# A change to a kernel

A Trainium2 kernel in raw Bass. Each change is traced through the code before it is run; then its result is given, and at the end why.

## The inputs

From the reference program:

~~~python
kernel_name = 'mk_perceiver_d2_seqx_r2_b53e89'
~~~

The reference program's inputs, by name, type and shape:

~~~text
x: float32 [32, 32, 512]
ctx_1024: float32 [32, 257, 512]
L0_attn_w_qkv: float32 [1536, 512]
L0_attn_w_proj: float32 [512, 512]
L0_attn_q_norm_w: float32 [32]
L0_attn_k_norm_w: float32 [32]
L0_ffn_gate_w: float32 [512, 32]
L0_ffn_gate_b: float32 [32]
L0_ffn_w1: float32 [32, 512, 2048]
L0_ffn_b1: float32 [32, 2048]
L0_ffn_w2: float32 [32, 2048, 512]
L0_ffn_b2: float32 [32, 512]
L1_xattn_Wq: float32 [512, 512]
L1_xattn_bq: float32 [512]
L1_xattn_Wk: float32 [512, 512]
L1_xattn_bk: float32 [512]
L1_xattn_Wv: float32 [512, 512]
L1_xattn_bv: float32 [512]
L1_xattn_Wo: float32 [512, 512]
L1_xattn_bo: float32 [512]
L1_attn_norm_g: float32 [512]
L1_attn_norm_b: float32 [512]
L1_attn_qw: float32 [512, 512]
L1_attn_kw: float32 [512, 512]
L1_attn_vw: float32 [512, 512]
L1_attn_ow: float32 [512, 512]
L1_attn_ob: float32 [512]
L1_attn_ffn_norm_g: float32 [512]
L1_attn_ffn_norm_b: float32 [512]
L1_attn_w1: float32 [1024, 512]
L1_attn_b1: float32 [1024]
L1_attn_w2: float32 [512, 1024]
L1_attn_b2: float32 [512]
L1_ffn_w_freq_real: float32 [512, 512]
L1_ffn_w_freq_imag: float32 [512, 512]
L1_ffn_bias: float32 [512]
~~~

## The kernel

This version passes the check below. Parts that the changes do not touch are left out, as marked.

~~~python
import numpy as np
from contextlib import ExitStack
import concourse.bass as bass
from concourse import mybir
B, T, D = 32, 32, 512
S = 257
P = 128
NT = B * T // P
HD = D // 2 + 1
NB = P // T
H, DH = 16, 32
HG, HQ = 4, 4
KD = D // P
SC = 128
SJ = 3
SL = S - 2 * SC
E, F = 32, 2048
CAP = 77
CAPP = 96
ST = 3
# ... lines 21 to 30 left out
class Steps:
    def __init__(self, eng, sem):
        self.eng, self.sem, self.base, self.per, self.i, self.k = eng, sem, 0, 0, None, 0
# ... lines 34 to 40 left out
    def step(self, ins):
        ins.then_inc(self.sem, 1)
        self.k += 1
        at = self.base + self.k
        self.eng.wait_ge(self.sem, at if self.i is None else self.i * self.per + at)
def run(stage):
    for _ in stage:
        pass
def interleave(order, **stages):
    for key in order:
        if key in stages:
            next(stages[key], None)
    for key, stage in stages.items():
        for _ in stage:
            raise AssertionError(f"a piece of {key} is left")
def perceiver_kernel(nc, x, ctx, ctxT, wqkv0T, wproj0T, qkw, qkw_sw, cosT, sinS, gate_w, gate_b,
# ... lines 57 to 60 left out
    HB = 4
    with ExitStack() as st:
        def sem(name):
            return st.enter_context(nc.semaphore(name))
        WORDS = 53160
        arena = st.enter_context(nc.sbuf_tensor("arena", [P, WORDS], fp32))
        ps = st.enter_context(nc.psum_tensor("ps", [P, 8, 512], fp32))
# ... lines 68 to 82 left out
            def take(self, *dims):
                n = int(np.prod(dims))
                assert self.at + n <= self.end, (dims, self.at + n - self.end)
                self.at += n
                return view(self.at - n, *dims)
        keep = Region(0, WORDS)
        x_sb = keep.take(NT, D)
        xhat = keep.take(NT, D)
        M_sb = keep.take(KD, D)
        id_sb, tri_sb, ones_sb, gones_sb = (keep.take(P) for _ in range(4))
# ... lines 93 to 95 left out
        wts = keep.take(2, NT)
# ... lines 97 to 117 left out
        W = Region(work_off, work_size)
        ctxT_sb = W.take(NB, KD, S)
        zeros = W.take(4, D)
        rA = Region(ring_off[0][0], 2 * RW)
        g_sb, hA, hTA = rA.take(S), rA.take(S), rA.take(SJ, P)
        qkn, ropeA, ropeB, qkr, sq = (rA.take(2 * H, DH) for _ in range(5))
        ms, rs = rA.take(2 * H), rA.take(2 * H)
        xn0, xnT0, xn1 = rA.take(D), rA.take(KD, P), rA.take(D)
        qT = rA.take(HG, P)
        Kbd = rA.take(NB, HG, P)
        vA = rA.take(D)
        sA, pA, pT = rA.take(H, T), rA.take(H, T), rA.take(H, T)
# ... lines 130 to 136 left out
        ATr, ATi, tmpM = rM.take(KD, D), rM.take(KD, D), rM.take(2, HD)
        W = Region(work_off, work_size)
        prob, t_a, t_b, oh1, oh2, cnt = (W.take(NT, E) for _ in range(6))
        off_sb = W.take(NT, E)
# ... lines 141 to 147 stand in the diff
            b2_sb.append(W.take(D))
            xeT.append(W.take(KD, CAPP))
            y_sb.append(W.take(D))
        rH = Region(NT * D, NT * D)
        h_sb, yp_sb = rH.take(ST, D), rH.take(ST, D)
        yg = view(ring_off[1][0], 2 * NT, D)
        rC = Region(ring_off[0][0], RW)
        WkT_sb, WvT_sb, WqT_sb, WoT_sb = (rC.take(KD, D) for _ in range(4))
        rC = Region(ring_off[0][1], RW)
        wqkv1_sb, ow_sb = rC.take(KD, 3 * D), rC.take(KD, D)
        rC = Region(ring_off[1][0], RW)
# ... lines 159 to 167 stand in the diff
        gs, gvar = W.take(2 * H), W.take(H)
        gm, g2, grs = (W.take(H) for _ in range(3))
        ssq, nrm = W.take(2), W.take(2)
        rC = Region(ring_off[1][1], RW)
        v_c, P_c, PT_c, kT_c = rC.take(2, D), rC.take(HG, S + 1), rC.take(2, HG * P), rC.take(KD, S)
        qT_c = rC.take(KD, P)
        qT_n = rC.take(KD, P)
        last_p, lastX_c, vlast_c = rC.take(HQ, NB), rC.take(HG, P), rC.take(HG, P)
        same_b, zero_c = rC.take(NB), rC.take(P)
        clast, clastT, vlast_all = rC.take(D), rC.take(KD, B), rC.take(D)
        mxc, nmx, smc, rsc = (rC.take(HG) for _ in range(4))
# ... lines 179 to 181 left out
        r1, t1, x2 = (rC.take(D) for _ in range(3))
# ... lines 183 to 186 left out
        consts_in, x_in, dft_in, wA_in, wC_in, b1_in = (sem(n) for n in (
            "consts_in", "x_in", "dft_in", "wA_in", "wC_in", "b1_in"))
        x0_in, id_in = sem("x0_in"), sem("id_in")
        pads_zero, zeros_set, xe_zeroed, half_set = (sem(n) for n in ("pads_zero", "zeros_set", "xe_zeroed", "half_set"))
        dve_step = sem("dve_step")
        at_ps, at_tmp, at_sb, m_ps, m_tmp, m_sb = (sem(n) for n in (
            "at_ps", "at_tmp", "at_sb", "m_ps", "m_tmp", "m_sb"))
        ln_stats, ln_rstd, xn_rdy, xT_ps, xT_rdy = ([sem(f"{n}{a}") for a in range(3)] for n in (
            "ln_stats", "ln_rstd", "xn_rdy", "xT_ps", "xT_rdy"))
        ctxT_in, ctx_in = sem("ctxT_in"), sem("ctx_in")
        x1_ps, g_rdy, hA_rdy, hTA_ps, hTA_rdy, gated_ps = (sem(n) for n in (
            "x1_ps", "g_rdy", "hA_rdy", "hTA_ps", "hTA_rdy", "gated_ps"))
        qkv_ps, sq_rdy, vA_rdy, ms_rdy, rs_rdy, qkr_rdy = (sem(n) for n in (
            "qkv_ps", "sq_rdy", "vA_rdy", "ms_rdy", "rs_rdy", "qkr_rdy"))
        qkT_ps, qkT_rdy, s_ps, sA_rdy, pA_rdy, PTb_rdy, oTA_ps, oTA_rdy, proj_ps, gate_ps, lg_rdy, bd_zero = (sem(n) for n in (
            "qkT_ps", "qkT_rdy", "s_ps", "sA_rdy", "pA_rdy", "PTb_rdy", "oTA_ps", "oTA_rdy", "proj_ps", "gate_ps", "lg_rdy", "bd_zero"))
        pr_sub, pr_exp, oh_rdy, cnt_ps, idx_rdy, scattered = (sem(n) for n in (
            "pr_sub", "pr_exp", "oh_rdy", "cnt_ps", "idx_rdy", "scattered"))
        w1_in, w2_in, b2_in, xe_in, y_stored = ([sem(f"{n}{s}") for s in range(2)] for n in (
            "w1_in", "w2_in", "b2_in", "xe_in", "y_stored"))
        xeT_ps, xeT_rdy, h_ps, h_out, hT_ps, hb_rdy, hT_rdy, y_ps, yp_out, fold_ps, y_rdy, fold_set = (sem(n) for n in (
# ... lines 208 to 214 stand in the diff
                             "v_ps", "v_ev", "pt_ps", "pt_ev", "pv_ps", "oT_c"))
        clast_in, clT_ps, clT_rdy, vlast_ps, vlast_rdy, vlast_out, vlast_in, vlast_zero, last_ps, lastX_rdy = (
            sem(n) for n in ("clast_in", "clT_ps", "clT_rdy", "vlast_ps", "vlast_rdy", "vlast_out", "vlast_in",
                             "vlast_zero", "last_ps", "lastX_rdy"))
        wo_ps, gs_rdy, gst_ps, gv_rdy, grs_rdy = (sem(n) for n in (
            "wo_ps", "gs_rdy", "gst_ps", "gv_rdy", "grs_rdy"))
        qkv1_ps, ssq_rdy, ssc_rdy, nrm_rdy, v1_rdy, q1_rdy, k1_rdy, qkT1_ps, qkT1_rdy, st_ps, PTd_rdy = (
            sem(n) for n in ("qkv1_ps", "ssq_rdy", "ssc_rdy", "nrm_rdy", "v1_rdy", "q1_rdy", "k1_rdy",
                             "qkT1_ps", "qkT1_rdy", "st_ps", "PTd_rdy"))
        oT1_ps, oT1_rdy, ow_ps, f1_ps, f1_rdy, f2_ps, spec_ps, out_rdy, stored = (sem(n) for n in (
# ... lines 225 to 231 stand in the diff
                  "ct" "ccth" "ccth" "cth" "c"
                  "ct" "cct" "cct" "ct" "c"
                  "ct" "cct" "ccc" "ct")
        NV = 2
        NXT = 2 * KD + 1
        def v_before(i, b): return NV * (NB * i + b)
        def v_after(i, b): return NV * (NB * i + (b + 1))
        def bS(q): return q
        def bV(n): return n
# ... lines 241 to 244 left out
        def rows(ap):
            return ap.rearrange("(k p) n -> p k n", p=P)
        def wait(eng, s, value):
            if not (isinstance(value, int) and value <= 0):
                eng.wait_ge(s, value)
        def first_at(eng, i, tile, s, value):
            if isinstance(i, int) and i == tile:
                eng.wait_ge(s, value)
        def phase_a(eng, gated, scored, attended, routed, spectral, my, per):
            run(gated(0))
            interleave(PLAN_A, a=scored(0), g=gated(1))
            interleave(PLAN_A, a=scored(1), g=gated(2), z=attended(0))
            with eng.Fori(2, NT - 1) as i:
                if my is not None:
                    my.loop(i, per, 2)
                interleave(PLAN_A, a=scored(i), g=gated(i + 1), z=attended(i - 1), w=routed(i - 2))
            if my is not None:
                my.leave(NT - 1)
            interleave(PLAN_A, a=scored(NT - 1), z=attended(NT - 2), w=routed(NT - 3))
            interleave("zwwmzzm", z=attended(NT - 1), w=routed(NT - 2), m=spectral)
# ... lines 265 to 273 stand in the diff
                interleave(PLAN_C, c=cross(i, True), t=tail(i - 1), h=head(i + 1))
            if my is not None:
                my.leave(NT - 1)
            interleave(PLAN_C, c=cross(NT - 1, False), t=tail(NT - 2))
            run(tail(NT - 1))
        block = st.enter_context(nc.Block())
        @block.sync
        def _(sp):
            sp.dma_start(x_sb[:, 0, :], x[0:P, :]).then_inc(x0_in, 16)
            sp.dma_start(id_sb, ident).then_inc(id_in, 16)
# ... lines 284 to 287 left out
            def load_ctx(i):
                sp.dma_start(ctx_sb.rearrange("p b j d -> p b (j d)"),
                             ctx[bass.ts(i, NB), 0:2 * SC, :].rearrange("b (p j) d -> p b (j d)", j=2)
                             ).then_inc(ctx_in, 16)
                sp.dma_start(ctxL_sb[0:SL, :, :], ctx[bass.ts(i, NB), 2 * SC:S, :].rearrange("b s d -> s b d")
# ... lines 293 to 295 left out
            for dst, src in ((wqkv0_sb, rows(wqkv0T)), (cos_sb, cosT), (sin_sb, sinS),
                             (qkw_sb, qkw.partition_broadcast(P)), (qkws_sb, qkw_sw.partition_broadcast(P)),
                             (wproj0_sb, rows(wproj0T))):
                sp.dma_start(dst, src).then_inc(wA_in, 16)
            sp.dma_start(x_sb[:, 1:NT, :], x[P:, :].rearrange("(i p) d -> p i d", p=P)).then_inc(x_in, 16)
# ... lines 301 to 306 left out
            for dst, src in ((causal_sb, causal), (gw_sb, rows(gate_w)), (gb_sb, gate_b.partition_broadcast(P)),
# ... lines 308 to 317 left out
            for dst, src in ((Wr_sb, Wr), (C_sb, dftC), (Wi_sb, Wi), (S_sb, dftS)):
                sp.dma_start(dst, rows(src)).then_inc(dft_in, 16)
            def load_w1(e, s):
                wait(sp, h_ps, ST * (e - 1))
                sp.dma_start(w1_sb[s], rows(w1[e])).then_inc(w1_in[s], 16)
            def load_w2(e, s):
                wait(sp, y_ps, ST * (e - 1))
                sp.dma_start(w2_sb[s].rearrange("p (n c) d -> p n (c d)", n=HB),
                             w2[e].rearrange("(n p c) d -> p n (c d)", n=HB, c=HB)).then_inc(w2_in[s], 16)
# ... lines 327 to 342 left out
            load_w2(E - 1, 1)
            def load_c(sm, *pairs):
                for dst, src in pairs:
# ... lines 346 to 368 stand in the diff
                    sp.dma_start(vlast_c[q * NB:(q + 1) * NB, :, q4[q]], rows4[:, :, q, :]).then_inc(vlast_in, 16)
            sp.wait_ge(vlast_rdy, 1)
            sp.dma_start(xe_dram[0:B, :], vlast_all[0:B, :]).then_inc(vlast_out, 16)
# ... lines 372 to 374 left out
            def tile_c(i, more):
                for b in range(2, NB):
                    sp.wait_ge(v_ps, v_after(i, b - 2))
                    load_ctxc(NB * i + b, b % 2)
                if more:
                    for b in range(2):
                        sp.wait_ge(v_ps, v_after(i, b + 2))
                        load_ctxc(NB * i + (NB + b), b)
                    sp.wait_ge(pv_ps, i + 1)
                    load_vlast(i + 1)
            def store(i):
                sp.wait_ge(out_rdy, i + 1)
# ... lines 387 to 392 stand in the diff
            tile_c(NT - 1, False)
            store(NT - 2)
            store(NT - 1)
            sp.wait_ge(stored, 16 * NT)
        @block.gpsimd
        def _(pool):
# ... lines 399 to 443 left out
            def store_y(e, s, more):
                pool.wait_ge(y_rdy, e + 1)
                pool.dma_start(y_dram[bass.ts(e, CAP), :], y_sb[s][0:CAP, :]).then_inc(y_stored[s], 16)
# ... lines 447 to 455 left out
            for s in range(2):
                pool.wait_ge(y_stored[s], 16 * (E // 2))
            for i in range(NT):
                for k in range(2):
# ... lines 460 to 462 left out
                    ).then_inc(gathered if i else gathered0, 16)
            def head(i):
                norm_root(0, NT + i)
                yield
                yield
                yield
            def cross(i, more):
                for _ in range(7 * NB):
                    yield
            def tail(i):
# ... lines 473 to 493 left out
        def _(act):
# ... lines 495 to 504 left out
            def spectral_chunk(m):
                for half in range(2):
# ... lines 507 to 510 left out
                    act.activation(tmpM[:, half, :], ps[:, 2 * half + 1, 0:HD], ACT.Copy).then_inc(at_tmp, 1)
# ... lines 512 to 516 left out
            def gated(i):
# ... lines 518 to 521 left out
                act.activation(g_sb, ps[:, 1, 0:S], ACT.Gelu_apprx_tanh).then_inc(g_rdy, 1)
# ... lines 523 to 526 left out
                act.activation(hTA[0:SL, 2, :], ps[0:SL, 0, 2 * P:3 * P], ACT.Copy).then_inc(hTA_rdy, 1)
# ... lines 528 to 531 left out
            def scored(i):
# ... lines 533 to 538 left out
                act.activation(vA, ps[:, 6, :], ACT.Copy).then_inc(vA_rdy, 1)
# ... lines 540 to 550 left out
            def attended(i):
# ... lines 552 to 555 left out
                act.activation(oTA, ps[:, 7, :].rearrange("p (k t) -> p k t", k=KD), ACT.Copy).then_inc(oTA_rdy, 1)
# ... lines 557 to 577 left out
            def rows_out(e, s):
                act.wait_ge(xeT_ps, e + 1)
                act.activation(xeT[s][:, :, 0:CAP], ps[:, 7, 0:KD * CAP].rearrange("p (k c) -> p k c", k=KD),
                               ACT.Copy).then_inc(xeT_rdy, 1)
            def hidden_out(e):
                for t in range(ST):
                    act.wait_ge(h_ps, ST * e + (t + 1))
                    act.activation(h_sb[:, t, :], ps[:, t, :], ACT.Copy).then_inc(h_out, 1)
            def gelu_out(e, s):
                for t in range(ST):
                    act.wait_ge(hb_rdy, ST * e + (t + 1))
# ... lines 589 to 600 left out
            def head(i):
                yield
                xT_out(0, NT + i, 6)
                yield
                yield
            def keys_out(bb):
                for m in range(KD):
                    act.wait_ge(k_ps, KD * bb + (m + 1))
                    act.activation(kT_c[:, m, :], ps[:, bK(m), 0:S], ACT.Identity,
                                   bias=bk_sb[:, m:m + 1], scale=1.0).then_inc(k_ev, 1)
                    if m == 1:
                        yield
            def cross(i, more):
                for b in range(NB):
                    bb = NB * i + b
                    for g in range(HG):
                        act.wait_ge(nmx_rdy, HG * bb + (g + 1))
                        act.activation(P_c[:, g, 0:S], ps[:, bS(g), 0:S], ACT.Exp, bias=nmx[:, g:g + 1],
                                       scale=SCALE, accum_out=smc[:, g:g + 1]).then_inc(exp_c, 1)
                    yield
                    yield
                    yield
                    for j in range(2):
                        act.wait_ge(pt_ps, 2 * bb + (j + 1))
                        act.activation(PT_c[:, j, :], ps[:, bT(j), :], ACT.Copy).then_inc(pt_ev, 1)
                    yield
                    if b < NB - 1 or more:
                        yield from keys_out(bb + 1)
                    else:
                        yield
                    yield
# ... lines 632 to 637 stand in the diff
                yield
                xT_out(1, 3 * i + NT, 5, gng_sb, gnb_sb)
                yield
                act.wait_ge(qkv1_ps, i + 1)
# ... lines 642 to 644 left out
                act.activation(v1, ps[:, 5, :], ACT.Copy).then_inc(v1_rdy, 1)
                act.wait_ge(nrm_rdy, i + 1)
                act.activation(qk1[:, 0, :], ps[:, 6, :], ACT.Copy, scale=nrm[:, 0:1]).then_inc(q1_rdy, 1)
                yield
                act.wait_ge(qkT1_ps, i + 1)
                act.activation(kT1, ps[:, 7, :].rearrange("p (k t) -> p k t", k=KD), ACT.Copy
                               ).then_inc(qkT1_rdy, 1)
                for q in range(HQ):
                    act.activation(Qbd1[q4[q], :, :, q4[q]],
                                   ps[q4[q], 6, :].rearrange("p (g b t) -> p b g t", g=HG, b=NB), ACT.Copy
# ... lines 655 to 658 left out
                act.activation(oT1, ps[:, 7, :], ACT.Copy).then_inc(oT1_rdy, 1)
# ... lines 660 to 670 left out
                yield
                xT_out(1, 3 * i + (NT + 2), 5)
                yield
                yield
# ... lines 675 to 684 stand in the diff
            TT, TS, STT = dve.tensor_tensor, dve.tensor_scalar, dve.scalar_tensor_tensor
            def bc(ap, *shape):
                return ap.broadcast_to(list(shape))
            def layer_norm(a, src, dst, n, done=None):
# ... lines 689 to 691 left out
                my.step(dve.bn_aggr(mv, stats))
                TS(veps, mv[:, 1:2], LN_EPS, None, ALU.add).then_inc(ln_stats[a], 1)
                dve.wait_ge(ln_rstd[a], n + 1)
                ins = TS(dst, src, mv[:, 0:1], rstd, ALU.subtract, ALU.mult)
                if done is None:
                    my.step(ins)
                else:
                    ins.then_inc(done, 1)
            my.step(dve.memset(PTb, 0.0))
            dve.memset(Kbd, 0.0).then_inc(bd_zero, 1)
            def tile_of(a, i):
                if isinstance(i, int):
                    return a[:, i, :]
                return a[:, bass.ds(i, 1), :].rearrange("p a d -> p (a d)")
            def gated(i):
                xt = tile_of(x_sb, i)
                first_at(dve, i, 1, x_in, 16)
# ... lines 709 to 712 left out
                TT(hA, g_sb, ps[:, 1, 0:S], ALU.mult).then_inc(hA_rdy, 1)
# ... lines 714 to 716 left out
                TT(xt, xt, ps[:, 2, :], ALU.add)
# ... lines 718 to 720 left out
            def scored(i):
# ... lines 722 to 729 left out
                TS(ms, ms, 1.0 / DH, RMS_EPS, ALU.mult, ALU.add).then_inc(ms_rdy, 1)
# ... lines 731 to 742 left out
                TT(qkr, ropeA, ropeB, ALU.add).then_inc(qkr_rdy, 1)
# ... lines 744 to 746 left out
            def attended(i):
# ... lines 748 to 753 left out
                TT(sA, sA, bc(mxA.unsqueeze(2), P, H, T), ALU.subtract).then_inc(sA_rdy, 1)
# ... lines 755 to 768 left out
            def routed(i):
                yield
                dve.wait_ge(gate_ps, i + 1)
                TT(tile_of(lg, i), ps[:, 7, 0:E], gb_sb, ALU.add).then_inc(lg_rdy, 1)
                yield
            def mirrored(dst, plain, other, done):
                scale = 1.0 if done is at_sb else 1.0 / D
                STT(dst[:, 0:HD], plain[:, 0:HD], scale, other[:, 0:HD], ALU.mult, ALU.add).then_inc(done, 1)
                STT(dst[:, HD:D], plain[:, HD - 2:0:-1], scale, other[:, HD - 2:0:-1],
                    ALU.mult, ALU.subtract).then_inc(done, 1)
            def spectral_chunk(m):
# ... lines 780 to 782 left out
                STT(ATi[:, m, 0:HD], tmpM[:, 1, :], -1.0, ps[:, 2, 0:HD], ALU.mult, ALU.add).then_inc(at_sb, 1)
                STT(ATi[:, m, HD:D], tmpM[:, 1, HD - 2:0:-1], -1.0, ps[:, 2, HD - 2:0:-1],
                    ALU.mult, ALU.subtract).then_inc(at_sb, 1)
# ... lines 786 to 812 left out
            TT(t_a, oh1, oh2, ALU.add).then_inc(oh_rdy, 1)
# ... lines 814 to 824 left out
            TT(fold_sb, fold_sb, id_sb[:, q4[3]], ALU.add).then_inc(fold_set, 1)
# ... lines 826 to 849 left out
            def parts_out(e, t):
                dve.wait_ge(y_ps, ST * e + (t + 1))
                dve.tensor_copy(yp_sb[:, t, :], ps[:, ST + t, :]).then_inc(yp_out, 1)
            def biased(e, s):
                b = b1_cen[:, :, e, :] if isinstance(e, int) else (
                    b1_cen[:, :, bass.ds(e, 1), :].rearrange("p c a n -> p (c a) n"))
                for t in range(ST):
                    dve.wait_ge(hT_ps, ST * e + (t + 1))
                    TT(hT[s][:, t].rearrange("p c (n u) -> p c n u", n=HB),
                       ps[:, t, :].rearrange("p (c n u) -> p c n u", c=HB, n=HB),
                       bc(b.unsqueeze(3), P, HB, HB, T), ALU.add).then_inc(hb_rdy, 1)
            def result_out(e, s, i):
                dve.wait_ge(fold_ps, e + 1)
                dve.wait_ge(b2_in[s], 16 * i + 16)
                wait(dve, y_stored[s], 16 * i)
                TT(y_sb[s][0:CAP, :], ps[0:CAP, 6, :], b2_sb[s][0:CAP, :], ALU.add).then_inc(y_rdy, 1)
            def expert(e, s, i):
                first = isinstance(e, int) and e == 0
                if not first:
                    if not (isinstance(e, int) and e == 1):
# ... lines 870 to 879 left out
                    expert(2 * i + s, s, i)
            result_out(E - 2, 0, E // 2 - 1)
            for t in range(ST):
# ... lines 883 to 900 stand in the diff
                step(TT(t1, src, src, ALU.mult))
                step(dve.reduce_sum(gs[:, 0:H], src.rearrange("p (g c) -> p g c", g=H), AX.X))
                dve.reduce_sum(gs[:, H:2 * H], t1.rearrange("p (g c) -> p g c", g=H), AX.X).then_inc(gs_rdy, 1)
            def group_norm(src, n, bank):
                dve.wait_ge(gst_ps, n + 1)
                step(dve.tensor_copy(gm, ps[:, bank, 0:H]))
                step(TT(g2, gm, gm, ALU.mult))
                step(TT(gvar, ps[:, bank, H:2 * H], g2, ALU.subtract))
                TS(gvar, gvar, 0.0, GN_EPS, ALU.max, ALU.add).then_inc(gv_rdy, 1)
                step(TT(t1.rearrange("p (g c) -> p g c", g=H), src.rearrange("p (g c) -> p g c", g=H),
                        bc(gm.unsqueeze(2), P, H, DH), ALU.subtract))
                dve.wait_ge(grs_rdy, n + 1)
                TT(xn.rearrange("p (g c) -> p g c", g=H), t1.rearrange("p (g c) -> p g c", g=H),
                   bc(grs.unsqueeze(2), P, H, DH), ALU.mult).then_inc(xn_rdy[1], 1)
# ... lines 915 to 920 stand in the diff
                        ALU.add))
# ... lines 922 to 927 stand in the diff
                    for g in range(HG):
                        dve.wait_ge(sc_ps, HG * bb + (g + 1))
                        step(dve.reduce_max(mxc[:, g:g + 1], ps[:, bS(g), 0:S], AX.X))
                        TS(nmx[:, g:g + 1], mxc[:, g:g + 1], -SCALE, None, ALU.mult).then_inc(nmx_rdy, 1)
                    dve.wait_ge(exp_c, HG * bb + HG)
                    step(dve.reciprocal(rsc, smc))
                    TT(last_p[:, :, b:b + 1], P_c[:, :, S - 1:S], rsc.unsqueeze(2), ALU.mult).then_inc(pn_rdy, 1)
                    for g in range(HG):
                        TS(P_c[:, g, 0:2 * P], P_c[:, g, 0:2 * P], rsc[:, g:g + 1], None, ALU.mult
# ... lines 937 to 944 stand in the diff
                    if b == NB - 1:
                        dve.wait_ge(last_ps, i + 1)
                        TT(lastX_c[0:NL].rearrange("p g (b t) -> p g b t", b=NB),
                           bc(ps[0:NL, bLast, 0:P].rearrange("p (g t) -> p g t", g=HG).unsqueeze(2), NL, HG, NB, T),
                           bc(same_b[0:NL].unsqueeze(1).unsqueeze(3), NL, HG, NB, T), ALU.mult).then_inc(lastX_rdy, 1)
                    yield
                    yield
                    yield
                    yield
            def decayed(i):
                dve.wait_ge(st_ps, i + 1)
                for b in range(NB):
                    STT(PTd[q4[b], :, q4[b]], ps[q4[b], 5, :].rearrange("p (h t) -> p h t", h=H), SCALE,
                        decay_sb[q4[b]], ALU.mult, ALU.mult).then_inc(PTd_rdy, 1)
            def tail(i):
                xt = tile_of(x_sb, i)
                dve.wait_ge(wo_ps, i + 1)
                step(TT(t1, ps[:, 6, :], bo_sb, ALU.add))
                TT(xt, xt, t1, ALU.add)
# ... lines 964 to 972 left out
                TS(qk1[:, 1, :], ps[:, 7, :], nrm[:, 1:2], None, ALU.mult).then_inc(k1_rdy, 1)
# ... lines 974 to 979 left out
                step(TT(t1, ps[:, 5, :], ob_sb, ALU.add))
                step(TT(x2, r1, t1, ALU.add))
# ... lines 982 to 988 left out
                step(TT(t1, ps[:, 7, :], fb2_sb, ALU.add))
                step(TT(t1, t1, x2, ALU.add))
                TT(xt, xt, t1, ALU.add)
                layer_norm(1, xt, xn, 2 * i + (NT + 1), xn_rdy[1])
                yield
                yield
                dve.wait_ge(spec_ps, i + 1)
                step(TT(x2, ps[:, 7, :], fbias_sb, ALU.add))
# ... lines 997 to 1011 stand in the diff
                for n, (lhsT, rhs) in enumerate(pairs):
                    ins = pe.matmul(dst, lhsT, rhs, start=(n == 0), stop=(n == len(pairs) - 1))
                if last is not None:
                    ins.then_inc(last, 1)
            def chunk(k):
                return slice(k * P, (k + 1) * P)
            def transposes(a, src, n, bank):
                pe.wait_ge(xn_rdy[a], n + 1)
                for k in range(KD):
                    ins = pe.transpose(ps[:, bank, chunk(k)], src[:, chunk(k)], id_sb)
                ins.then_inc(xT_ps[a], 1)
            def product(bank, pairs, last=None):
                group(ps[:, bank, 0:HD], [(a[:, k, cs], f[:, k, :]) for a, cs, f in pairs for k in range(KD)], last)
            def spectral_chunk(m):
                for half, (f0, f1) in enumerate(((C_sb, S_sb), (S_sb, C_sb))):
# ... lines 1027 to 1029 left out
                    product(2 * half, [(Wr_sb, chunk(m), f0)])
                    product(2 * half + 1, [(Wi_sb, chunk(m), f1)], at_ps)
# ... lines 1032 to 1038 left out
            def gated(i):
                yield
                pe.wait_ge(xn_rdy[0], i + 1)
                for k in range(KD):
                    ins = pe.transpose(ps[:, 0, chunk(k)], xn0[:, k:D:KD], id_sb)
# ... lines 1044 to 1061 left out
                for j in range(SJ):
                    r = SC if j < 2 else SL
                    for b in range(NB):
                        keys = ctx_sb[:, b, j, :] if j < 2 else ctxL_sb[0:SL, b, :]
# ... lines 1066 to 1147 left out
            def hidden(e, s, i, t):
# ... lines 1149 to 1151 left out
                wait(pe, hb_rdy, ST * e + (t + 1 - ST))
# ... lines 1153 to 1157 left out
            def turned(e):
                for t in range(ST):
                    pe.wait_ge(h_out, ST * e + (t + 1))
# ... lines 1161 to 1163 left out
            def result(e, s, i, t):
                if t == 0:
                    pe.wait_ge(w2_in[s], 16 * i + 16)
                pe.wait_ge(hT_rdy, ST * e + (t + 1))
                wait(pe, yp_out, ST * e + (t + 1 - ST))
                for c in range(HB):
                    for n in range(HB):
                        ins = pe.matmul(ps[q4[n], ST + t, :], hT[s][:, t, c, q4[n]], w2_sb[s][:, n * HB + c, :],
                                        start=(c == 0), stop=(c == HB - 1))
                ins.then_inc(y_ps, 1)
            def folded(e):
                pe.wait_ge(yp_out, ST * e + ST)
                wait(pe, y_rdy, e)
                for t in range(ST):
                    ins = pe.matmul(ps[q4[t], 6, :], fold_sb, yp_sb[:, t, :], start=True, stop=True)
                ins.then_inc(fold_ps, 1)
            def expert(e, s, i, last=False):
                first, second = (isinstance(e, int) and e == n for n in range(2))
                ip = i if s == 1 else i - 1
                hidden(e, s, i, 0)
                if not (first or second):
                    folded(e - 2)
# ... lines 1186 to 1202 left out
                    expert(2 * i + s, s, i)
            expert(E - 2, 0, E // 2 - 1)
            expert(E - 1, 1, E // 2 - 1, True)
            result(E - 1, 1, E // 2 - 1, 0)
# ... lines 1207 to 1213 stand in the diff
                yield
                pe.wait_ge(xT_rdy[0], NT + i + 1)
                for m in range(KD):
                    group(ps[:, 6, chunk(m)], [(WqT_sb[:, k, chunk(m)], xnT[:, k, :]) for k in range(KD)],
                          q_ps if m == KD - 1 else None)
                yield
            def keys(i, b, before):
                pe.wait_ge(ctxc_in[b % 2], 32 * i + 16 * (b // 2 + 1))
                for m in range(KD):
                    if before is not None:
                        ib, bp = before
                        if m < 2:
                            pe.wait_ge(v_ev, v_before(ib, bp) + (m + 1))
                            if m == bLast and bp == NB - 1:
                                pe.wait_ge(lastX_rdy, ib + 1)
                        else:
                            pe.wait_ge(pt_ev, 2 * (NB * ib + bp) + (m - 1))
                    group(ps[:, bK(m), 0:S],
                          [(WkT_sb[:, k, chunk(m)], ctxT_c[:, k, (b % 2) * S:(b % 2 + 1) * S]) for k in range(KD)],
# ... lines 1233 to 1245 stand in the diff
                                            start=True, stop=True)
                        ins.then_inc(sc_ps, 1)
                    yield
                    for n in range(NV):
# ... lines 1250 to 1259 stand in the diff
                        for q in range(HQ):
                            ins = pe.transpose(ps[:, bT(j), chunk(q)], P_c[:, q, j * P:(j + 1) * P], id_sb)
                        ins.then_inc(pt_ps, 1)
                    if b == NB - 1:
                        pe.wait_ge(v_ev, v_before(i, b) + NV)
                        pe.transpose(ps[0:NL, bLast, 0:P], last_p.rearrange("p q b -> p (q b)"), id_sb
                                     ).then_inc(last_ps, 1)
                    yield
                    if b < NB - 1:
                        yield from keys(i, b + 1, (i, b))
                    elif more:
                        yield from keys(i + 1, 0, (i, b))
# ... lines 1272 to 1274 left out
                    pe.wait_ge(pt_ev, 2 * bb + 2)
                    pe.wait_ge(v_ev, v_before(i, b) + NV)
                    if b == 0:
                        pe.wait_ge(vlast_in, 16 * HQ * (i + 1))
                    for g in range(HG):
                        if g == HG - 1 and (b < NB - 1 or more):
                            pe.wait_ge(k_ev, KD * bb + 2 * KD)
                            if b == NB - 1:
                                pe.wait_ge(Qbd_rdy, i + 2)
                        for j in range(2):
                            for q in range(HQ):
                                h = HQ * g + q
                                pe.matmul(ps[q4[q], bPV, g * P + b * T:g * P + (b + 1) * T],
                                          v_c[:, j, h * DH:(h + 1) * DH],
                                          PT_c[:, j, q * P + g * T:q * P + (g + 1) * T],
                                          start=False, stop=False)
                    if b == NB - 1:
                        if not more:
                            pe.wait_ge(lastX_rdy, i + 1)
                        for g in range(HG):
                            for q in range(HQ):
                                ins = pe.matmul(ps[q4[q], bPV, chunk(g)], vlast_c[0:NL, g, q4[q]],
# ... lines 1297 to 1302 left out
            def tail(i):
# ... lines 1304 to 1324 left out
                for g in range(HG):
                    for b in range(NB):
                        ins = pe.matmul(ps[q4[b], 5, chunk(g)], kT1[:, g, q4[b]], Qbd1[:, b, g, :],
# ... lines 1328 to 1331 left out
                for g in range(HG):
                    for q in range(HQ):
                        h = HQ * g + q
                        ins = pe.matmul(ps[q4[q], 7, chunk(g)], v1[:, h * DH:(h + 1) * DH], PTd[:, h, :],
# ... lines 1336 to 1339 left out
                group(ps[:, 5, :], [(oT1[:, chunk(k)], ow_sb[:, k, :]) for k in range(KD)], ow_ps)
# ... lines 1341 to 1346 left out
                pe.wait_ge(wF_in, 16 * WF)
                for f in range(FT2):
                    group(ps[:, 5 + f // 4, chunk(f % 4)],
                          [(fw1_sb[:, k, chunk(f)], xnT[:, k, :]) for k in range(KD)],
                          f1_ps if f % 4 == 3 else None)
                yield
                for f in range(FT2):
                    pe.wait_ge(f1_rdy, FT2 * i + (f + 1))
                    ins = pe.matmul(ps[:, 7, :], hT2[:, f, :], fw2_sb[:, f, :], start=(f == 0), stop=(f == FT2 - 1))
                ins.then_inc(f2_ps, 1)
                yield
                transposes(1, xn, 3 * i + (NT + 2), 5)
                yield
# ... lines 1360 to 1376 stand in the diff
    ang = 2.0 * np.pi * ((n[:, None] * n[None, :]) % D) / D
    c["dftC"] = np.cos(ang).astype(np.float32)[:, 0:HD]
    c["dftS"] = np.sin(ang).astype(np.float32)[:, 0:HD]
    c["ident"] = np.eye(P, dtype=np.float32)
# ... lines 1381 to 1383 left out
    c["gones"] = ((p[:, None] // T == p[None, :] // T) / float(T * D // H)).astype(np.float32)
    t = np.arange(T)
# ... lines 1386 to 1393 left out
    dec = np.zeros((T, H, T), np.float32)
# ... lines 1395 to 1399 left out
def columns(v):
    return v.reshape(-1, P).T
def kernel(**inputs):
# ... lines 1403 to 1407 left out
    ctx = a["ctx_1024"]
    laid = {
        "x": a["x"].reshape(B * T, D),
        "ctx": ctx,
        "ctxT": ctx.transpose(0, 2, 1).reshape(B, KD, P, S),
# ... lines 1413 to 1439 left out
~~~

## The check

Each version is built for the chip and then run in the instruction-level simulator with its race detector on. The run must end, and the outputs must be finite and agree with the reference within bounds. A version can fail by a data race, a semaphore race, a deadlock, NaN or inf, wrong values, a read of memory that it has not written, or a refusal by the build. The simulator fills memory that was never written with NaN and refuses most reads of bytes that still belong to an earlier tile.

## Change 1, to the kernel above

~~~diff
--- before.py
+++ after.py
@@ -141,7 +141,8 @@
         pm1, pm2, rv1, rv2 = (W.take(NT) for _ in range(4))
         kk, pos, val, gidx, sidx = (W.take(2, NT) for _ in range(5))
         W = Region(work_off, work_size)
-        h0, xe0, xe1, h1 = W.take(ST, HB, HB * T), W.take(D), W.take(D), W.take(ST, HB, HB * T)
+        h0, xe0, xe1, _, h1 = (W.take(ST, HB, HB * T), W.take(D), W.take(D), W.take(2 * KD),
+                               W.take(ST, HB, HB * T))
         hT, xe_sb = [h0, h1], [xe0, xe1]
         b2_sb, xeT, y_sb = [], [], []
         for _ in range(2):
@@ -159,9 +160,10 @@
         fw1_sb, fw2_sb = rC.take(KD, F2), rC.take(FT2, D)
         W = Region(work_off, work_size)
         ctxT_c = W.take(KD, 2 * S)
+        bv_sb = W.take(D)
         PTd = W.take(H, P)
         Qbd1 = PTd.rearrange("p (b g) t -> p b g t", b=NB)
-        bv_sb, bo_sb, ob_sb, fb2_sb, fbias_sb = (W.take(D) for _ in range(5))
+        bo_sb, ob_sb, fb2_sb, fbias_sb = (W.take(D) for _ in range(4))
         decay_sb = W.take(H, T)
         gng_sb, gnb_sb, fng_sb, fnb_sb = (W.take(KD) for _ in range(4))
         fb1_sb = W.take(FT2)
@@ -208,7 +210,8 @@
             "xeT_ps", "xeT_rdy", "h_ps", "h_out", "hT_ps", "hb_rdy", "hT_rdy", "y_ps", "yp_out", "fold_ps", "y_rdy",
             "fold_set"))
         b1_ps = sem("b1_ps")
-        gathered, gathered0, moe_added, wK_in, wF_in = (sem(n) for n in ("gathered", "gathered0", "moe_added", "wK_in", "wF_in"))
+        gathered, gathered0, moe_added, wK_in, wV_in, wF_in = (sem(n) for n in (
+            "gathered", "gathered0", "moe_added", "wK_in", "wV_in", "wF_in"))
         ctxc_in = [sem(f"ctxc_in{s}") for s in range(2)]
         q_ps, Qbd_rdy, k_ps, k_ev, sc_ps, nmx_rdy, exp_c, pn_rdy, v_ps, v_ev, pt_ps, pt_ev, pv_ps, oT_c = (
             sem(n) for n in ("q_ps", "Qbd_rdy", "k_ps", "k_ev", "sc_ps", "nmx_rdy", "exp_c", "pn_rdy",
@@ -225,7 +228,7 @@
             "oT1_ps", "oT1_rdy", "ow_ps", "f1_ps", "f1_rdy", "f2_ps", "spec_ps", "out_rdy", "stored"))
         SCALE = DH ** -0.5
         N_CONST = 7
-        WA, WK, WC, WF = 6, 3, 16, 2
+        WA, WK, WV, WC, WF = 6, 3, 3, 13, 2
         q4 = [slice(32 * q, 32 * q + 32) for q in range(4)]
         PLAN_A = "gzawgawgzgagzaga"
         PLAN_C = ("ct" "cct" "cct" "cc"
@@ -265,9 +268,8 @@
             run(routed(NT - 1))
         def phase_c(eng, head, cross, tail, my, per, after_head=None):
             run(head(0))
-            if after_head is not None:
-                after_head()
-            interleave(PLAN_C, c=cross(0, True), h=head(1))
+            beside = {} if after_head is None else after_head()
+            interleave(PLAN_C, c=cross(0, True), h=head(1), **beside)
             with eng.Fori(1, NT - 1) as i:
                 if my is not None:
                     my.loop(i, per, 1)
@@ -346,23 +348,24 @@
                     sp.dma_start(dst, src).then_inc(sm, 16)
             sp.wait_ge(h_ps, ST * (E - 1))
             load_c(wK_in, (WkT_sb, rows(WkT)), (bk_sb, bk), (bq_sb, bq))
-            load_c(wC_in, (WvT_sb, rows(WvT)), (WqT_sb, rows(WqT)), (WoT_sb, rows(WoT)))
+            load_c(wV_in, (WvT_sb, rows(WvT)), (WqT_sb, rows(WqT)))
+            load_c(wC_in, (WoT_sb, rows(WoT)))
             sp.wait_ge(y_ps, ST * (E - 1))
-            load_c(wC_in, (wqkv1_sb, rows(wqkv1T)), (ow_sb, rows(owT)))
             def load_ctxc(bb, s):
                 sp.dma_start(ctxT_c[:, :, s * S:(s + 1) * S],
                              ctxT[bb].rearrange("k p s -> p k s")).then_inc(ctxc_in[s], 16)
             load_ctxc(0, 0)
+            load_c(wV_in, (bv_sb, bv.partition_broadcast(P)))
+            load_ctxc(1, 1)
+            load_c(wC_in, (wqkv1_sb, rows(wqkv1T)), (ow_sb, rows(owT)))
+            sp.wait_ge(y_ps, ST * E)
+            sp.dma_start(clast[0:B, :], ctx[:, S - 1:S, :].rearrange("b s d -> b (s d)")).then_inc(clast_in, 16)
             for s in range(2):
                 sp.wait_ge(y_stored[s], 16 * (E // 2))
-            sp.dma_start(clast[0:B, :], ctx[:, S - 1:S, :].rearrange("b s d -> b (s d)")).then_inc(clast_in, 16)
-            load_ctxc(1, 1)
-            load_c(wC_in, (bv_sb, bv.partition_broadcast(P)), (bo_sb, bo.partition_broadcast(P)),
+            load_c(wC_in, (bo_sb, bo.partition_broadcast(P)),
                    (gng_sb, gng), (gnb_sb, gnb), (decay_sb, decay), (ob_sb, ob.partition_broadcast(P)),
                    (fng_sb, fng), (fnb_sb, fnb), (fb1_sb, fb1), (fb2_sb, fb2.partition_broadcast(P)),
                    (fbias_sb, fbias.partition_broadcast(P)))
-            sp.wait_ge(moe_added, 2 * NT)
-            load_c(wF_in, (fw1_sb, rows(fw1T)), (fw2_sb, rows(fw2T)))
             def load_vlast(i):
                 rows4 = xe_dram[bass.ts(i, NB), :].rearrange("b (g q d) -> b g q d", g=HG, q=HQ)
                 for q in range(HQ):
@@ -387,6 +390,8 @@
                 sp.dma_start(out[bass.ts(i, P), :], x_sb[:, bass.ds(i, 1), :].rearrange("p a d -> p (a d)")
                              ).then_inc(stored, 16)
             tile_c(0, True)
+            sp.wait_ge(moe_added, 2 * NT)
+            load_c(wF_in, (fw1_sb, rows(fw1T)), (fw2_sb, rows(fw2T)))
             with sp.Fori(1, NT - 1) as i:
                 tile_c(i, True)
                 store(i - 1)
@@ -632,6 +637,7 @@
                     if b == NB - 1:
                         act.wait_ge(pv_ps, i + 1)
                         act.activation(oTc, ps[:, bPV, :], ACT.Copy).then_inc(oT_c, 1)
+                        first_at(act, i, 0, wC_in, 16 * WC)
                     yield
             def tail(i):
                 yield
@@ -675,10 +681,12 @@
             act.wait_ge(wK_in, 16 * WK)
             act.wait_ge(y_ps, ST * E)
             run(keys_out(0))
-            act.wait_ge(clT_ps, 1)
-            act.activation(clastT, ps[:, 5, 0:KD * B].rearrange("p (k b) -> p k b", k=KD), ACT.Copy).then_inc(clT_rdy, 1)
-            act.wait_ge(wC_in, 16 * WC)
-            phase_c(act, head, cross, tail, None, None)
+            def lasts_turned():
+                act.wait_ge(clT_ps, 1)
+                act.activation(clastT, ps[:, 5, 0:KD * B].rearrange("p (k b) -> p k b", k=KD), ACT.Copy
+                               ).then_inc(clT_rdy, 1)
+                return {}
+            phase_c(act, head, cross, tail, None, None, lasts_turned)
         @block.vector
         def _(dve):
             my = Steps(dve, dve_step)
@@ -883,18 +891,18 @@
                 parts_out(E - 1, t)
             result_out(E - 1, 1, E // 2 - 1)
             dve.wait_ge(y_ps, ST * E)
-            for s in range(2):
-                dve.wait_ge(y_stored[s], 16 * (E // 2))
             step(dve.memset(PTd, 0.0))
             dve.memset(vlast_c, 0.0).then_inc(vlast_zero, 1)
             step(dve.memset(zero_c[0:1, :], 0.0))
             step(dve.reduce_sum(same_b[0:NL, :], id_sb[0:NL, 0:NL].rearrange("p (q b) -> p b q", q=HQ), AX.X))
+            def add_expert(i, k):
+                ins = STT(x_sb[:, i, :], yg[:, 2 * i + k, :], wts[:, k, i:i + 1], x_sb[:, i, :],
+                          ALU.mult, ALU.add)
+                ins.then_inc(moe_added, 1)
+                dve.wait_ge(moe_added, 2 * i + k + 1)
             def add_experts(i):
                 for k in range(2):
-                    ins = STT(x_sb[:, i, :], yg[:, 2 * i + k, :], wts[:, k, i:i + 1], x_sb[:, i, :],
-                              ALU.mult, ALU.add)
-                    ins.then_inc(moe_added, 1)
-                    dve.wait_ge(moe_added, 2 * i + k + 1)
+                    add_expert(i, k)
             dve.wait_ge(gathered0, 32)
             add_experts(0)
             def group_sums(src):
@@ -915,6 +923,9 @@
             def head(i):
                 layer_norm(0, tile_of(x_sb, i), xn, NT + i, xn_rdy[0])
                 yield
+                if isinstance(i, int) and i == 0:
+                    values_out(0, 0, 0)
+                    values_out(0, 0, 1)
                 yield
                 dve.wait_ge(q_ps, i + 1)
                 step(TT(qT_n, ps[:, 6, :].rearrange("p (k t) -> p k t", k=KD), bc(bq_sb.unsqueeze(2), P, KD, P),
@@ -922,6 +933,9 @@
                 yield
             def queries():
                 dve.tensor_copy(qT_c, qT_n).then_inc(Qbd_rdy, 1)
+            def values_out(i, b, n):
+                dve.wait_ge(v_ps, v_before(i, b) + (n + 1))
+                TT(v_c[:, n, :], ps[:, bV(n), :], bv_sb, ALU.add).then_inc(v_ev, 1)
             def cross(i, more):
                 for b in range(NB):
                     bb = NB * i + b
@@ -937,8 +951,8 @@
                            ).then_inc(pn_rdy, 1)
                     yield
                     for n in range(NV):
-                        dve.wait_ge(v_ps, v_before(i, b) + (n + 1))
-                        TT(v_c[:, n, :], ps[:, bV(n), :], bv_sb, ALU.add).then_inc(v_ev, 1)
+                        if not (isinstance(i, int) and i == 0 and b == 0):
+                            values_out(i, b, n)
                         if n == 0 and b == NB - 1 and more:
                             queries()
                         yield
@@ -997,15 +1011,23 @@
                 TT(xt, xt, x2, ALU.add).then_inc(out_rdy, 1)
                 yield
             def other_tiles():
-                queries()
+                yield
                 dve.wait_ge(gathered, 32 * (NT - 1))
                 for i in range(1, NT):
-                    add_experts(i)
+                    for k in range(2):
+                        add_expert(i, k)
+                        if (i, k) not in ((1, 0), (NT - 1, 1)):
+                            yield
                 dve.wait_ge(wC_in, 16 * WC)
+                yield
+            def first_tile():
+                queries()
+                dve.wait_ge(vlast_ps, 1)
+                TT(vlast_all[0:B, :], ps[0:B, 7, :], bv_sb[0:B, :], ALU.add).then_inc(vlast_rdy, 1)
+                return {"t": other_tiles()}
             dve.wait_ge(wK_in, 16 * WK)
-            dve.wait_ge(vlast_ps, 1)
-            TT(vlast_all[0:B, :], ps[0:B, 6, :], bv_sb[0:B, :], ALU.add).then_inc(vlast_rdy, 1)
-            phase_c(dve, head, cross, tail, my, 43, other_tiles)
+            dve.wait_ge(wV_in, 16 * WV)
+            phase_c(dve, head, cross, tail, my, 43, first_tile)
         @block.tensor
         def _(pe):
             def group(dst, pairs, last=None):
@@ -1207,7 +1229,6 @@
             folded(E - 2)
             for t in range(1, ST):
                 result(E - 1, 1, E // 2 - 1, t)
-            folded(E - 1)
             def head(i):
                 yield
                 transposes(0, xn, NT + i, 6)
@@ -1233,13 +1254,18 @@
                           k_ps)
                     if m == 1:
                         yield
+            def values(n, s):
+                group(ps[:, bV(n), :],
+                      [(ctxT_c[:, k, s * S + n * P:s * S + (n + 1) * P], WvT_sb[:, k, :]) for k in range(KD)], v_ps)
             def cross(i, more):
                 for b in range(NB):
                     bb = NB * i + b
                     s = b % 2
-                    if isinstance(i, int) and i == 0 and b == 0:
+                    opening = isinstance(i, int) and i == 0 and b == 0
+                    if opening:
                         pe.wait_ge(Qbd_rdy, 1)
                         pe.wait_ge(k_ev, KD)
+                        pe.wait_ge(v_ev, NV)
                     for q in range(HQ):
                         for g in range(HG):
                             ins = pe.matmul(ps[q4[g], bS(q), 0:S], qT_c[q4[q], g, q4[b]], kT_c[q4[q], g, :],
@@ -1250,10 +1276,9 @@
                         if b == 0 and n == 0:
                             for q in range(HQ):
                                 pe.matmul(ps[q4[q], bPV, :], zero_c[0:1, 0:DH], bv_sb[0:1, :], start=True, stop=False)
-                        pe.wait_ge(exp_c, HG * bb + (n + 1))
-                        group(ps[:, bV(n), :],
-                              [(ctxT_c[:, k, s * S + n * P:s * S + (n + 1) * P], WvT_sb[:, k, :]) for k in range(KD)],
-                              v_ps)
+                        if not opening:
+                            pe.wait_ge(exp_c, HG * bb + (n + 1))
+                            values(n, s)
                         yield
                     pe.wait_ge(pn_rdy, (HG + 1) * bb + (HG + 1))
                     for j in range(2):
@@ -1360,17 +1385,24 @@
                 pe.wait_ge(xT_rdy[1], NXT * i + (NT + NXT))
                 group(ps[:, 7, :], [(xnT[:, k, :], M_sb[:, k, :]) for k in range(KD)], spec_ps)
                 yield
+            def lasts():
+                pe.wait_ge(clast_in, 16)
+                for k in range(KD):
+                    ins = pe.transpose(ps[:, 5, k * B:(k + 1) * B], clast[0:B, chunk(k)], id_sb[0:B, 0:B])
+                ins.then_inc(clT_ps, 1)
+                pe.wait_ge(clT_rdy, 1)
+                group(ps[0:B, 7, :], [(clastT[:, k, :], WvT_sb[:, k, :]) for k in range(KD)], vlast_ps)
+                return {}
             pe.wait_ge(wK_in, 16 * WK)
-            run(keys(0, 0, None))
-            pe.wait_ge(clast_in, 16)
-            for k in range(KD):
-                ins = pe.transpose(ps[:, 5, k * B:(k + 1) * B], clast[0:B, chunk(k)], id_sb[0:B, 0:B])
-            ins.then_inc(clT_ps, 1)
-            pe.wait_ge(wC_in, 16 * WC)
-            pe.wait_ge(clT_rdy, 1)
-            pe.wait_ge(y_rdy, E)
-            group(ps[0:B, 6, :], [(clastT[:, k, :], WvT_sb[:, k, :]) for k in range(KD)], vlast_ps)
-            phase_c(pe, head, cross, tail, None, None)
+            first_keys = keys(0, 0, None)
+            next(first_keys)
+            folded(E - 1)
+            run(first_keys)
+            pe.wait_ge(wV_in, 16 * WV)
+            for n in range(NV):
+                pe.wait_ge(k_ev, n + 1)
+                values(n, 0)
+            phase_c(pe, head, cross, tail, None, None, lasts)
 def constants():
     c = {}
     n = np.arange(D)
~~~

### Trace

1. The hunks in order.
   - Arena: 8 pad words before h1; bv_sb moves ahead of PTd.
   - Semaphores: wV_in is new (WV=3); WC goes from 16 to 13.
   - phase_c: after_head() may return a stage for the first interleave.
   - sync: loads are split over wV_in and wC_in. bv_sb and ctxT_c slot 1 load earlier. clast waits on `y_ps, ST * E`. The fw loads move behind tile_c(0).
   - scalar: clastT moves behind head(0). The wC_in wait moves into cross(0), behind the oTc copy.
   - vector: the y_stored waits go; the adds become a 14-piece stage; the first values_out sits in head(0); vlast reads bank 7.
   - tensor: folded(E-1) moves between the key groups; values come before the scores; lasts() is new; the preamble waits on wC_in and `y_rdy, E` go.

2. Arena. h0 is 3*4*128 = 1536 words, xe0 ends at 2048, xe1 at 2560, and h1 starts at 2568. In phase C, ctxT_c is 4*514 = 2056, bv_sb spans 2056..2568, and PTd 2568..4616. So ctxT_c and bv_sb touch only h0, xe0, xe1 and the pad. Their loads follow `y_ps, ST * (E - 1)` = 93, which ends result(30), the last reader of h0; expert 31's rows were transposed before its hidden work. The MoE layout ends at 4104 + 2*1408 = 6920, and phase C already takes at least 7176 of the same region, so the pad fits.

3. Does the vector engine write over y_sb now that its y_stored waits are gone? PTd covers h1 (read by result(31), y_ps 96) and b2_sb[0] (4104..4616), whose last reader is result_out(30): folded(E-1) waits y_rdy 31, and the vector engine waits fold_ps 32 before it writes PTd. y_sb[0] starts at 5000. bo_sb, ob_sb, fb2_sb, fbias_sb and decay_sb (4616..7176) load after sync's y_stored waits. Later phase-C buffers in W lie above 7176. No overlap.

4. Key groups beside the last expert. Groups m=0,1 use two banks, then folded(E-1) waits `yp_out, ST * e + ST` = 96, then groups 2 and 3 run. The definition of bK is left out; the waits in keys fit bK(m)=m. Banks 0..2 are free since hT_rdy 96 preceded result(31,2), and bank 3 after yp_out 96. The first two groups need only wK_in, which depends on h_ps 93, and ctxc_in[0], which depends on y_ps 93, so fold_ps 32 is reachable.

5. Early values. `pe.wait_ge(k_ev, n + 1)` frees bank n, v_ps reaches 2, and head(0) on the vector engine adds bv_sb after wV_in = 48 (WvT, WqT, bv: three loads). Scores wait `v_ev, NV`. The skip in cross keeps v_ev at two per context, so v_before is unchanged.

6. Bank 6 without `y_rdy, E`: the head(0) transposes wait xn_rdy[0] = 9, raised by layer_norm after result_out(31) on the vector engine, whose queue is strict FIFO. Bank 5 in lasts() follows yp_out 96. Bank 7 held xeT for expert 31, copied before its hidden work. Its next use, in tail(0), follows gs_rdy, raised by the vector engine after it read vlast.

7. Stage counts. PLAN_C holds 28 c, 3 h and 3+4+4+3 = 14 t. other_tiles yields 1 + 12 + 1 = 14. Tile 1 is complete in piece 2; the first h falls after the fifth t. moe_added reaches 16 in piece 14, and sync waits for it only after tile_c(0). The sync queue issues every wC load before it waits on vlast_rdy, so no cycle appears. Steps per trip stay 43, since add_expert and values_out use other semaphores.

8. Who orders the wC weights for the tensor engine? It formerly waited `pe.wait_ge(wC_in, 16 * WC)` in its preamble; that line is gone, and wV_in covers only WvT, WqT and bv_sb. wqkv1_sb and ow_sb are read after xn_rdy[1] and later signals of tail(0), raised by the vector engine after piece 14 waits wC_in = 208. That chain holds.

9. WoT_sb is the other one, loaded on wC_in. The line that reads it is left out (tail lines 1304 to 1324, or 1297 to 1302). Counting tensor tail pieces back from spec_ps as 14: 13 transposes, 12 f2, 11 f1, 10 transposes, 9 group statistics, 8 ow, 7 oT1, 6 st, 5 qkT1, 4 qkv1, 3 transposes, 2 statistics, 1 the wo product. The vector tail also opens with `dve.wait_ge(wo_ps, i + 1)`. So wo runs at t1 of the first loop trip or earlier, after oTc is ready.

10. Does oT_c carry the weight load? The scalar code is `act.activation(oTc, ps[:, bPV, :], ACT.Copy).then_inc(oT_c, 1)` and only then `first_at(act, i, 0, wC_in, 16 * WC)`. The increment to 1 precedes the wait, so it says nothing about wC_in. The first scalar increment behind that wait is exp_c 17, which the tensor engine meets in c2 of trip 1; c1 is scores only, with no wait printed.

11. Does the vector engine carry it? Its wC_in wait is piece 14, behind the 28th c. v_ev, pn_rdy, lastX_rdy and Qbd_rdy 2 are all raised earlier, in cross(0). gs_rdy follows wo_ps, too late.

12. Could clast_in or vlast_in stand in, being issued later on the same sync queue? The Trainium skill's DMA page states that completion is not FIFO per issuing engine and that only the full 16 means all data landed. So they likely do not. A wC_in wait could stand in the unseen tail lines, but the old preamble wait made it needless, and first_at could not fire there, as tail(0) runs with a loop register.

13. Forecast: addresses, banks, counts and progress close. The open place is WoT_sb: its DMA write and the first wo matmul likely have no semaphore path between them on the printed lines. In time the load lands early, so values would be right, but the race detector would report unordered accesses. Doubt remains over the unseen tail lines and how the detector treats one DMA queue.

Verdict before the run: it fails with a data race (chance of passing: 36 in 100).

### Result

The version passed the check. It also gave the right result on a Trainium2 chip.

## Why change 1 passed

A near version deadlocked:

~~~text
DeadlockException: Deadlock detected!
simulate(): machine quiescent with 65 timeline(s) still parked — deadlock:
  core 0 I-1982: parked on SemWait { wait: SyncWait { sync_type: semaphore, id: 201, ant_name: Some("sc_ps"), wait_mode: sem_ge_imm, wait_value: Some(5), wait_reg: None }, receive_overhead_ns: 7 }
  core 0 I-208: parked on SemWait { wait: SyncWait { sync_type: semaphore, id: 191, ant_name: Some("moe_added"), wait_mode: sem_ge_imm, wait_value: Some(16), wait_reg: None }, receive_overhead_ns: 0 }
[cut]
~~~

From that version to this one:

~~~diff
--- before.py
+++ after.py
@@ -367,6 +367,4 @@
                    (fng_sb, fng), (fnb_sb, fnb), (fb1_sb, fb1), (fb2_sb, fb2.partition_broadcast(P)),
                    (fbias_sb, fbias.partition_broadcast(P)))
-            sp.wait_ge(moe_added, 2 * NT)
-            load_c(wF_in, (fw1_sb, rows(fw1T)), (fw2_sb, rows(fw2T)))
             def load_vlast(i):
                 rows4 = xe_dram[bass.ts(i, NB), :].rearrange("b (g q d) -> b g q d", g=HG, q=HQ)
@@ -393,4 +391,6 @@
                              ).then_inc(stored, 16)
             tile_c(0, True)
+            sp.wait_ge(moe_added, 2 * NT)
+            load_c(wF_in, (fw1_sb, rows(fw1T)), (fw2_sb, rows(fw2T)))
             with sp.Fori(1, NT - 1) as i:
                 tile_c(i, True)
~~~

The riskiest place is where sync waits for all expert additions. The change turns those of tiles 1 to 7 from a block before cross(0) into the pieces of `other_tiles`, interleaved with it, so `moe_added` reaches 16 only in its last piece. Sync must therefore not hold back anything cross(0) needs before then.

In the near version `sp.wait_ge(moe_added, 2 * NT)` stands before the `vlast_rdy` wait and the store of vlast_all, and before every load in `tile_c(0, True)`. The tensor engine needs `pe.wait_ge(vlast_in, 16 * HQ * (i + 1))`, value 64, in the first context's product.

The message shows two parts of the ring. I-208 is parked on `moe_added` 16. I-1982 is parked on `sc_ps` 5, which is the vector engine's first reduce of context 1. PLAN_C opens with seven c and three t, so by then two additions of tile 0 and three later ones have run: `moe_added` is 5. The third party is likely the tensor engine at `vlast_in`; its line is cut.

In this version the wait follows `tile_c(0, True)`, which needs none of the fw weights. Cross(0) can finish, piece 14 raises 16, and the loads reach `wF_in` for tail(0). fw1_sb and fw2_sb still load only after the additions. The rule, that a wait must not precede on its queue what its increments need, comes from the code and the message.

The trace in hindsight. Step 13 went wrong as a forecast; the chain that step 8 closes for wqkv1_sb and ow_sb stands. Step 10's reading of `act.activation(oTc, ps[:, bPV, :], ACT.Copy).then_inc(oT_c, 1)` before the `wC_in` wait is right. But the wo product and its waits are not printed, and step 13 still built a race on "no semaphore path between them on the printed lines". The run reported none. Whether an unseen wait orders WoT_sb, or the detector counts the sync queue's order, stays open; the chip's one right result does not prove the order.

Step 7 closed the true hazard too fast: "The sync queue issues every wC load before it waits on vlast_rdy, so no cycle appears". It placed the `moe_added` wait after tile_c(0) but never followed `vlast_in` 64 or the context loads that cross(0) needs from that queue. Those printed lines show why the position matters. Its conclusion and its counts of 14 pieces and 16 additions are right.

To carry over. When work that ran before a phase is spread over it, find each wait for its final count and check that nothing queued behind that wait is needed by the phase before the count is reached.
